# Masked attention, a gated recurrent layer, and top-2 routed expert networks

A Trainium2 kernel in raw Bass, and a series of changes to it. Each change is traced through the code, then its result is given.

The kernel runs a sequence of blocks in which each engine has its own instruction stream, and semaphores order the engines against each other. The attention and gated layers loop over `B = 32` batch entries with `skewed`, which staggers stages by a lead and rotates them over buffer slots. `route` then turns the top-2 expert choices into token lists: the vector engine builds one-hot buffers `ohhi2` and `ohlo2` for 16 columns per part, and gpsimd and the scalar engine each write one half of `rhs2`. The tensor engine accumulates four parts of 16 matmuls into `pi`, after waiting on `s_lo`, `s_rhs` and `s_tok`, and raises `s_inv` so that a slot can be reused two parts later. `experts` gathers tokens by these lists, runs `NT = 72` tiles through the expert weights and scatters the results.

## The inputs

The reference program's inputs, by name, type and shape:

~~~text
x: float32 [32, 128, 128]
ctx_1024: float32 [32, 128, 128]
mask_Bx1xSxS2_ik1: int32 [32, 1, 128, 128]
g_xattn: float32 [2]
g_ffn: float32 [2]
L0_ffn_Wg: float32 [128, 8]
L0_ffn_W1: float32 [8, 128, 512]
L0_ffn_b1: float32 [8, 512]
L0_ffn_W2: float32 [8, 512, 128]
L0_ffn_b2: float32 [8, 128]
L1_xattn_igate_w: float32 [8, 384]
L1_xattn_igate_b: float32 [8]
L1_xattn_fgate_w: float32 [8, 384]
L1_xattn_fgate_b: float32 [8]
L1_xattn_ln_scale: float32 [128]
L1_ffn_expert_tokens: float32 [8, 128]
L1_ffn_W1: float32 [8, 128, 512]
L1_ffn_b1: float32 [8, 512]
L1_ffn_W2: float32 [8, 512, 512]
L1_ffn_b2: float32 [8, 512]
L1_ffn_W3: float32 [8, 512, 128]
L1_ffn_b3: float32 [8, 128]
~~~

## The kernel

This version passes the check below. Parts that the changes do not touch are left out, as marked.

~~~python
import concourse.bass as bass
from concourse import mybir
from contextlib import ExitStack
F32 = mybir.dt.float32
F32R = mybir.dt.float32r
BF16 = mybir.dt.bfloat16
I32 = mybir.dt.int32
U32 = mybir.dt.uint32
ALU = mybir.AluOpType
ACT = mybir.ActivationFunctionType
AX = mybir.AxisListType
P = 128
B = 32
E = 8
F = 512
FC = F // P
NH0, DH0 = 16, 8
NH1, DH1 = 8, 16
TOPK = 2
NT = TOPK * B + E
UPTO = ''
LN_EPS = 1e-5
NORM_EPS = 1e-6
BIG = 1e9
CF_ID, CF_UPI, CF_IOTA, CF_P, CF_E, CF_THR, CF_J, CF_U, CF_W = 0, 128, 256, 384, 385, 641, 897, 969, 1041
CB_ID, CB_UPS, CB_ONE, CB_TRI, CB_SEL, CB_T, CB_SELM, CB_W = 0, 128, 256, 384, 512, 544, 608, 616
def constants():
    import numpy as np
    p = np.arange(P)
    cf = np.zeros((P, CF_W), np.float32)
    cf[:, CF_ID:CF_ID + P] = np.eye(P)
    cf[:, CF_UPI:CF_UPI + P] = p[:, None] <= p[None, :]
    cf[:, CF_IOTA:CF_IOTA + P] = p
    cf[:, CF_P] = p
    cf[:, CF_E:CF_E + E * B] = np.repeat(np.arange(E), B)
    cf[:, CF_THR:CF_THR + E * B] = np.tile(np.arange(B) * P, E)
# ... lines 37 to 47 left out
def wait(eng, sem, value):
    if not isinstance(value, int) or value > 0:
        eng.wait_ge(sem, value)
# ... lines 51 to 55 left out
    def __init__(self, eng, sem, i, per):
        self.eng, self.sem, self.base, self.per, self.n = eng, sem, i * (per or 0), per, 0
# ... lines 58 to 72 left out
    def end(self):
        assert self.per in (None, self.n), (self.n, self.per)
def woven(stages):
    while stages:
        stages = [st for st in stages if next(st, stages) is not stages]
def skewed(eng, n, stages, unroll=2, slots=2):
    groups = [st if isinstance(st, list) else [st] for st in stages]
    leads = [lead for group in groups for lead, _ in group]
    def issue(group, tile):
        issued = [stage(*tile(lead)) for lead, stage in group if tile(lead)]
        woven([st for st in issued if st is not None])
    def step(j):
        for group in groups:
            issue(group, lambda lead: (j + lead, (j + lead) % slots, (j + lead) // 2) if 0 <= j + lead < n else None)
    first = 2 + max(0, -min(leads))
    first += -first % unroll
    last = n - max(0, max(leads))
    last -= (last - first) % unroll
    for j in range(-max(leads), first):
        step(j)
    with eng.Fori(first // unroll, last // unroll) as jj:
        for k in range(unroll):
            for group in groups:
                issue(group, lambda lead: (unroll * jj + k + lead, (k + lead) % slots, (unroll // 2) * jj + (k + lead) // 2))
    for j in range(last, n - min(leads)):
        step(j)
def build(nc, cf_d, cb_d, x_d, ctx_d, mask_d, gx_d, gf_d, wg0_d, w01_d, b01_d, w02_d, b02_d, igw_d,
          igb_d, fgw_d, fgb_d, lns_d, tok_d, w11_d, b11_d, w12_d, b12_d, w13_d, b13_d, out_d):
    def dram(name, shape, dt=F32):
        return nc.dram_tensor(name, shape, dt).ap()
# ... lines 103 to 105 left out
    def sb(stack, name, shape, dt=F32):
        return stack.enter_context(nc.sbuf_tensor(name, shape, dt))
    def ps(stack, name, shape=(P, 512), dt=F32):
        return stack.enter_context(nc.psum_tensor(name, list(shape), dt))
    def sem(stack, name):
        return stack.enter_context(nc.semaphore(name))
# ... lines 112 to 133 left out
    def vfence(v):
        fences[0] = (fences[0] + 1) % 32
        v.memset(junk[0][:, fences[0]:fences[0] + 1], 0.0)
    def gfence(g):
        fences[1] = (fences[1] + 1) % 32
        g.tensor_tensor(junk[1][:, fences[1]:fences[1] + 1], half[:], half[:], ALU.mult)
# ... lines 140 to 146 left out
    with ExitStack() as st:
# ... lines 148 to 152 left out
        with nc.Block() as block:
            @block.sync
            def _(sp):
                sp.dma_start(cf[:], cf_d).then_inc(s_c, 16)
                sp.dma_start(cbf[:], cb_d).then_inc(s_c, 16)
                for n, bd in enumerate((b01_d, b11_d, b12_d)):
                    sp.dma_start(braw[n * E * FC:(n + 1) * E * FC, :], bd.rearrange("e (c p) -> (e c) p", p=P)).then_inc(s_b, 16)
                for to, row, arrived in ((gts[:, 0:2], gx_d, s_gt), (gts[:, 2:4], gf_d, s_gt), (lnsc[:], lns_d, s_gt),
                                         (gbias[:, 0, :], igb_d, s_small), (gbias[:, 1, :], fgb_d, s_small)):
                    sp.dma_start(to, row.rearrange("(a n) -> a n", a=1).broadcast_to([P, row.shape[0]])).then_inc(arrived, 16)
                sp.dma_start(wr[0][:], wg0_d).then_inc(s_gt, 16)
                for to, bd in zip(bout, (b02_d, b13_d)):
                    sp.dma_start(to[:], bd.rearrange("e d -> (e d)").rearrange("(a n) -> a n", a=1).broadcast_to([P, E * P])).then_inc(s_w, 16)
            @block.scalar
            def _(act):
                with nc.allow_non_contiguous_dma(reason="small weights, transposed on the way in"):
                    act.dma_start(wr[1][:], tok_d.rearrange("e d -> d e")).then_inc(s_small, 16)
                    for r in range(3):
                        act.dma_start(wgate[:, r, 0:NH1], igw_d[:, r * P:(r + 1) * P].rearrange("h d -> d h")).then_inc(s_small, 16)
                        act.dma_start(wgate[:, r, NH1:], fgw_d[:, r * P:(r + 1) * P].rearrange("h d -> d h")).then_inc(s_small, 16)
                act.wait_ge(s_gt, 4 * 16)
                nc.scalar.activation(gts[:], gts[:], ACT.Tanh).then_inc(s_t, 1)
            @block.gpsimd
            def _(g):
                g.memset(half[:], -0.5)
                g.memset(none[:], 0)
            @block.tensor
            def _(pe):
                pe.wait_ge(s_c, 32)
                pe.wait_ge(s_b, 3 * 16)
                nc.tensor.transpose(pb[:, 0:3 * E * FC], braw[:], ident[0:3 * E * FC, 0:3 * E * FC]).then_inc(s_bt, 1)
            @block.vector
            def _(v):
                v.wait_ge(s_c, 32)
                v.tensor_copy(cb[:], cbf[:])
                v.wait_ge(s_bt, 1)
                v.tensor_copy(bT[:], pb[:, 0:3 * E * FC])
                v.wait_ge(s_t, 1)
                v.tensor_scalar(lnsc[:], lnsc[:], gts[:, 1:2], None, ALU.mult)
    def router_pe_dve(st, l):
# ... lines 193 to 202 left out
        return o
    def pe_xnT(pe, o):
        def stage(i, k, h):
            pe.wait_ge(o["xn_ready"], i + 1)
            wait(pe, o["score_read"], i)
            nc.tensor.transpose(o["ps"][:, 0:P], o["xn"][:, k % 2, :], ident).then_inc(o["xn_t"], 1)
        return stage
    def pe_score(pe, o, l):
        def stage(i, k, h):
            pe.wait_ge(o["xnT_ready"], i + 1)
            nc.tensor.matmul(o["ps"][:, P:P + E], o["xnT"][:, k % 2, :], wr[l][:], start=True, stop=True).then_inc(o["score_mm"], 1)
        return stage
    def act_xnT(act, o):
        def stage(i, k, h):
            act.wait_ge(o["xn_t"], i + 1)
            nc.scalar.activation(o["xnT"][:, k % 2, :], o["ps"][:, 0:P], ACT.Copy).then_inc(o["xnT_ready"], 1)
        return stage
    def dve_top(v, o):
# ... lines 221 to 237 left out
    HR = 64
    def head_of(g, t):
        return 2 * (4 * (g // 2) + t) + g % 2
    with ExitStack() as st:
# ... lines 242 to 280 left out
        with nc.Block() as block:
            @block.sync
            def _(sp):
                def load(i, k, h):
                    wait(sp, s["mask_bits"], i - 1)
                    sp.dma_start(xs[:, bass.ds(i, 1), :], x_d[bass.ds(i, 1), :, :].rearrange("a s d -> s a d")).then_inc(s_in[k], 16)
                    sp.dma_start(cx[:, bass.ds(i, 1), :], ctx_d[bass.ds(i, 1), :, :].rearrange("a s d -> s a d")).then_inc(s_in[k], 16)
                    sp.dma_start(mk[:, k, :], mask_d[bass.ds(i, 1), :, :, :].rearrange("a b q k -> (a b q) k")).then_inc(s_in[k], 16)
                    if isinstance(i, int) and i == 4:
                        sp.dma_start(w01, w01_d.rearrange("e d f -> d e f")).then_inc(s_w, 16)
                        for e in range(E):
                            sp.dma_start(w02[:, e], w02_d[e].rearrange("(c p) d -> p c d", p=P)).then_inc(s_w, 16)
                skewed(sp, B, [(5, load), (-4, sp_xn(sp, o, 0))])
                for k in range(2):
                    sp.wait_ge(o["stored"][k], 16 * B // 2)
                sp.wait_ge(s_w, 16 * (3 + E))
                sp.wait_ge(s_small, 16 * 9)
# ... lines 298 to 330 left out
            def _(v):
# ... lines 332 to 373 left out
                    v.wait_ge(s["max_done"], 4 * i + 4)
                    wait(v, s["m_t"], i)
                    ch = Chain(v, s["m_step"], i, 3)
                    yield from ch.step(v.tensor_copy(m3[:, :, 0:8], mx[:]))
                    yield from ch.step(v.tensor_tensor(mr[:], mx[:], m3[:, :, 0:8], ALU.subtract))
                    yield from ch.step(v.tensor_copy(m3[:, :, 8:16], mr[:]))
                    ch.end()
                    v.tensor_tensor(m3[:, :, 16:24], mr[:], m3[:, :, 8:16], ALU.subtract).then_inc(s["m_ready"], 1)
                def attended(i, k, h):
                    v.wait_ge(s["out_t"], i + 1)
                    ov = pv[:].rearrange("p (n d) -> p n d", d=32)
                    ch = Chain(v, s["o_step"], i, 4)
                    yield from ch.step(v.reciprocal(rd[:], ov[:, :, DH0]))
                    for a in range(2):
                        last = v.tensor_tensor(at[:].rearrange("p (a t b) d -> p a b t d", a=2, b=2)[:, a],
                                               ov[:, 8 * a:8 * a + 8, 0:DH0].rearrange("p (b t) d -> p b t d", b=2),
                                               rd[:, 8 * a:8 * a + 8].rearrange("p (b t) -> p b t", b=2).unsqueeze(3).broadcast_to([P, 2, 4, DH0]), ALU.mult)
                    last.then_inc(s["o_read"], 1)
                    yield
# ... lines 393 to 408 left out
            def _(act):
                def operand(n, i, k):
                    act.wait_ge(s["qk_t"], 2 * i + n + 1)
                    wait(act, s["s2_done"], 4 * i - 12)
                    nc.scalar.activation((qT, kT)[n][:, k].rearrange("p a b -> p (a b)"), pqk[:], ACT.Copy).then_inc(s["qk_ready"], 1)
                def max_rows(i, k, h):
                    act.wait_ge(s["m_t"], i + 1)
                    wait(act, s["s2_done"], 4 * i - 4)
                    nc.scalar.activation(mT[:, k % 2, :], pqk[:, 0:P], ACT.Copy).then_inc(s["mT_ready"], 1)
                def exps(i, k, h):
                    for g in range(4):
                        act.wait_ge(s["s2_done"], 4 * i + g + 1)
                        if g == 0:
                            wait(act, s["av_done"], i - 1)
                        nc.scalar.activation(pr[:, k % 2, g, :], p2[g % 2][:], ACT.Exp, scale=float(DH0) ** -0.5).then_inc(s["exp_done"], 1)
                def weighted(i, k, h):
                    act.wait_ge(s["av_done"], i + 1)
                    wait(act, s["out_t"], i - 1)
                    nc.scalar.activation(ao[:, k % 2, :], po[:], ACT.Copy).then_inc(s["ao_ready"], 1)
                skewed(act, B, [(1, lambda i, k, h: operand(0, i, k)), (1, lambda i, k, h: operand(1, i, k)), (-1, exps),
                                (-5, act_xnT(act, o)), (-2, weighted), (0, max_rows)], unroll=4, slots=4)
            @block.tensor
            def _(pe):
                mm = nc.tensor.matmul
                def first(i, k, h):
                    pe.wait_ge(s["qk_ready"], 2 * i + 2)
                    pe.wait_ge(s["mask_ready"], i + 1)
                    for g in range(4):
                        wait(pe, s["max_done"], 4 * i + g - 1)
                        mm(p1[g % 2][:].rearrange("p (t k) -> p t k", t=4), identb,
                           mb[:, bass.ds(i, 1), :].broadcast_to([P, 4, P]), start=True, stop=True)
                        rows = slice(HR * (g % 2), HR * (g % 2) + HR)
                        for t in range(4):
                            last = mm(p1[g % 2][:, t * P:(t + 1) * P], qT[rows, k, 4 * (g // 2) + t, :],
                                      kT[rows, k, 4 * (g // 2) + t, :], start=False, stop=True, skip_group_check=True)
                        last.then_inc(s["s1_done"], 1)
                def turn(n, i, k):
                    pe.wait_ge(s["qx_ready" if n == 0 else "kx_ready"], i + 1)
                    wait(pe, s["qk_ready"], 2 * i + n)
                    if n == 0:
                        wait(pe, s["mT_ready"], i - 1)
                    x = (qx, kx)[n]
                    for t in range(8):
                        last = nc.tensor.transpose(pqk[:, t * P:(t + 1) * P], x[:, k % 2, 2 * t:2 * t + 2, :].rearrange("p h d -> p (h d)"), identb)
                    last.then_inc(s["qk_t"], 1)
                def turn_m(i, k, h):
                    pe.wait_ge(s["m_ready"], i + 1)
                    pe.wait_ge(s["qk_ready"], min(2 * i + 4, 2 * B) if isinstance(i, int) else 2 * i + 4)
                    nc.tensor.transpose(pqk[:, 0:P], m3[:].rearrange("p g t -> p (g t)"), identb).then_inc(s["m_t"], 1)
                def second(i, k, h):
                    pe.wait_ge(s["mT_ready"], i + 1)
                    for g in range(4):
# ... lines 461 to 470 left out
                        last.then_inc(s["s2_done"], 1)
                def weigh(i, k, h):
                    pe.wait_ge(s["exp_done"], 4 * i + 4)
                    pe.wait_ge(s["vx_ready"], i + 1)
# ... lines 475 to 478 left out
                                      pr[:, k % 2, g, t * P:(t + 1) * P], start=True, stop=True)
                    last.then_inc(s["av_done"], 1)
                def turn_out(i, k, h):
                    pe.wait_ge(s["ao_ready"], i + 1)
                    wait(pe, s["o_read"], i)
                    for g in range(4):
                        last = nc.tensor.transpose(pv[:, g * P:(g + 1) * P], ao[:, k % 2, g * P:(g + 1) * P], ident)
                    last.then_inc(s["out_t"], 1)
                skewed(pe, B, [(-6, pe_score(pe, o, 0)), (-3, turn_out), (1, lambda i, k, h: turn(0, i, k)), (0, first),
                               (1, lambda i, k, h: turn(1, i, k)), (-1, second), (-5, pe_xnT(pe, o)), (-2, weigh), (0, turn_m)],
                       unroll=4, slots=4)
    if UPTO == "A":
        return keep
    def route(l):
        with ExitStack() as st:
            def t(name, shape, dt=F32):
                return sb(st, f"{name}_r{l}", shape, dt)
            one = t("one", [P, E * B])
            oh = [t("oh0", [P, E, B]), t("oh1", [P, E, B])]
            sel = t("sel", [P, E, B], BF16)
            pre = t("pre", [P, E, B])
            tot = t("tot", [P, E, B])
# ... lines 501 to 504 left out
            slf = t("slf", [P, B, 2])
            slot = t("slot", [P, B, 2], I32)
            dsti = t("dsti", [P, NT], I32)
            unused = t("unused", [P, NT])
            hi = t("hi", [P, B, 2], I32)
            lo = t("lo", [P, B, 2], I32)
            hif, lof = t("hif", [P, B, 2]), t("lof", [P, B, 2])
            cmpj = t("cmpj", [P, NT, E])
            tef = t("tef", [P, NT])
            H = B // 2
            ohlo2 = t("ohlo", [P, 2, H, P], BF16)
            ohhi2 = t("ohhi", [P, 2, H, NT], BF16)
            rhs2 = t("rhs", [P, 2, H, 2, NT], BF16)
            srcf = t("srcf", [P, NT])
            wx = t("wx", [P, B])
            pp, pt, pi = [ps(st, f"{n}_r{l}") for n in ("pp", "pt", "pi")]
            s_st, s_sel, s_pre, s_lo, s_hi, s_rhs, s_tok, s_inv = [sem(st, f"{n}_r{l}") for n in
                ("route_step", "sel_ready", "prefix_done", "ohlo_ready", "ohhi_ready", "tile_lists_ready", "token_lists_ready", "inverse_done")]
            if l == 0:
                s_wx, s_we = sem(st, "gap_ready"), sem(st, "gap_exp")
            with nc.Block() as block:
                @block.tensor
                def _(pe):
                    pe.wait_ge(s_sel, 1)
                    se = sel[:].rearrange("p e t -> p (e t)")
                    nc.tensor.matmul(pp[:, 0:E * B], cb[:, CB_UPS:CB_UPS + P], se, start=True, stop=True)
                    nc.tensor.matmul(pt[:, 0:E * B], cb[:, CB_ONE:CB_ONE + P], se, start=True, stop=True).then_inc(s_pre, 1)
                    for part in range(TOPK * B // H):
                        pe.wait_ge(s_lo, part + 1)
                        pe.wait_ge(s_rhs, part + 1)
                        pe.wait_ge(s_tok, part + 1)
                        for m in range(H):
                            last = nc.tensor.matmul(pi[:, 0:2 * NT], ohlo2[:, part % 2, m, :], rhs2[:, part % 2, m].rearrange("p a j -> p (a j)"),
                                                    start=(part == 0 and m == 0), stop=(part == TOPK * B // H - 1 and m == H - 1))
                        last.then_inc(s_inv, 1)
                @block.gpsimd
                def _(g):
                    for part in range(TOPK * B // H):
                        g.wait_ge(s_hi, part + 1)
                        g.tensor_tensor(rhs2[:, part % 2, :, 0, :], ohhi2[:, part % 2],
                                        cb[:, CB_T + part * H:CB_T + (part + 1) * H].unsqueeze(2).broadcast_to([P, H, NT]),
                                        ALU.mult).then_inc(s_rhs, 1)
                @block.scalar
                def _(act):
                    if l == 0:
                        act.wait_ge(s_wx, 1)
                        nc.scalar.activation(wx[:], wx[:], ACT.Exp).then_inc(s_we, 1)
                    for part in range(TOPK * B // H):
                        act.wait_ge(s_hi, part + 1)
                        nc.scalar.activation(rhs2[:, part % 2, :, 1, :], ohhi2[:, part % 2], ACT.Copy, scale=cf[:, CF_P:CF_P + 1]).then_inc(s_tok, 1)
                @block.vector
                def _(v):
                    ch = Chain(v, s_st, 0, None)
                    tt, ts = v.tensor_tensor, v.tensor_scalar
                    eb = cf[:, CF_E:CF_E + E * B].rearrange("p (e t) -> p e t", e=E)
                    for k in range(2):
                        ch(tt(oh[k][:], topi[:, :, k].unsqueeze(1).broadcast_to([P, E, B]), eb, ALU.is_equal))
                    tt(sel[:], oh[0][:], oh[1][:], ALU.add).then_inc(s_sel, 1)
                    if l == 0:
                        tt(wx[:], topv[:, :, 1], topv[:, :, 0], ALU.subtract).then_inc(s_wx, 1)
                        v.wait_ge(s_we, 1)
                        ch(ts(wt[:, :, 1], wx[:], 1.0, None, ALU.add))
# ... lines 567 to 572 left out
                    ch(v.memset(one[:], 1.0))
                    v.wait_ge(s_pre, 1)
                    ch(v.tensor_copy(pre[:].rearrange("p e t -> p (e t)"), pp[:, 0:E * B]))
                    ch(v.tensor_copy(tot[:].rearrange("p e t -> p (e t)"), pt[:, 0:E * B]))
# ... lines 577 to 583 left out
                    ch(v.tensor_tensor_scan(end[:], one[:, 0:E], nte[:], 0.0, ALU.mult, ALU.add))
                    ch(tt(off[:], end[:], nte[:], ALU.subtract))
                    ch(v.scalar_tensor_tensor(off[:], off[:], float(P), exc[:, :, 0], ALU.mult, ALU.subtract))
                    ch(tt(pre[:], pre[:], exc[:], ALU.add))
                    ch(tt(pre[:], pre[:], off[:].unsqueeze(2).broadcast_to([P, E, B]), ALU.add))
                    for k in range(2):
                        ch(tt(oh[k][:], oh[k][:], pre[:], ALU.mult))
                        ch(v.tensor_reduce(slf[:, :, k], oh[k][:].rearrange("p e t -> p t e"), AX.X, ALU.add))
                    ch(v.tensor_copy(slot[:], slf[:]))
                    ch(ts(hi[:], slot[:], 7, None, ALU.arith_shift_right))
                    ch(ts(lo[:], slot[:], P - 1, None, ALU.bitwise_and))
                    ch(v.tensor_copy(hif[:], hi[:]))
                    ch(v.tensor_copy(lof[:], lo[:]))
                    lf = lof[:].rearrange("p t k -> p (t k)")
                    hf = hif[:].rearrange("p t k -> p (t k)")
                    jb = cf[:, CF_J:CF_J + NT]
                    for part in range(TOPK * B // H):
                        ms = slice(part * H, (part + 1) * H)
                        wait(v, s_inv, part - 1)
                        ohlo, ohhi = ohlo2[:, part % 2], ohhi2[:, part % 2]
                        tt(ohhi, hf[:, ms].unsqueeze(2).broadcast_to([P, H, NT]), jb.unsqueeze(1).broadcast_to([P, H, NT]),
                           ALU.is_equal).then_inc(s_hi, 1)
                        tt(ohlo, lf[:, ms].unsqueeze(2).broadcast_to([P, H, P]),
                           cf[:, CF_IOTA:CF_IOTA + P].unsqueeze(1).broadcast_to([P, H, P]), ALU.is_equal).then_inc(s_lo, 1)
                    ch(tt(cmpj[:], end[:].unsqueeze(1).broadcast_to([P, NT, E]), jb.unsqueeze(2).broadcast_to([P, NT, E]), ALU.is_le))
                    ch(v.tensor_reduce(tef[:], cmpj[:], AX.X, ALU.add))
                    ch(ts(tef[:], tef[:], float(E - 1), None, ALU.min))
                    ch(v.tensor_copy(texp[:], tef[:]))
                    v.wait_ge(s_inv, TOPK * B // H)
                    ch(ts(srcf[:], pi[:, 0:NT], float(P), None, ALU.mult))
                    ch(tt(srcf[:], srcf[:], pi[:, NT:2 * NT], ALU.add))
                    ch(ts(unused[:], srcf[:], 0.0, None, ALU.is_equal))
                    ch(tt(unused[:], unused[:], cf[:, CF_U:CF_U + NT], ALU.mult))
                    ch(tt(unused[:], unused[:], srcf[:], ALU.add))
                    ch(ts(unused[:], unused[:], float((NT - 1) * P), None, ALU.add))
                    ch(v.tensor_copy(dst[:], unused[:]))
                    ch(ts(srcf[:], srcf[:], float(-P), 0.0, ALU.add, ALU.max))
                    ch(v.tensor_copy(dsti[:], srcf[:]))
                    ch(ts(src[:], dsti[:], 8, 7, ALU.arith_shift_right, ALU.logical_shift_left))
                    ch(ts(dsti[:], dsti[:], P - 1, None, ALU.bitwise_and))
                    ch(tt(src[:], src[:], dsti[:], ALU.bitwise_or))
                    ch.end()
    route(0)
    if UPTO == "R":
        return keep
    def experts(l, hidden, w_out, fn, layer0, loads=()):
        L = len(hidden)
        with ExitStack() as st:
            ix, iy = sb(st, f"ix_f{l}", [P, 2], I32), sb(st, f"iy_f{l}", [P, 2], I32)
            xg = sb(st, f"xg_f{l}", [P, 2, P])
            act_in = [sb(st, f"in{n}_f{l}", [P, 2, (F if n else P)]) for n in range(L + 1)]
            mats = hidden + [(w_out, FC)]
            cols = [F] * L + [P]
            wb = [sb(st, f"w{n}_f{l}", [P, 2, c * cols[n]]) for n, (_, c) in enumerate(mats)]
# ... lines 638 to 649 left out
            with nc.Block() as block:
                @block.gpsimd
                def _(g):
                    def gather(i, k, h):
                        wait(g, s_t, i - 1)
                        g.tensor_tensor(ix[:, k:k + 1], src[:, bass.ds(i, 1)], none[:], ALU.add).then_inc(s_ix, 1)
                        wait_apart(g, s_ix, i + 1, gfence)
                        g.indirect_dma_start(xg[:, k, :], None, xn_d[l], bass.IndirectOffsetOnAxis(ix[:, k:k + 1], axis=0)).then_inc(s_g[k], 16)
                    def scatter(i, k, h):
                        wait_apart(g, s_y, 2 * i + 2, gfence)
                        g.indirect_dma_start(y_d[l], bass.IndirectOffsetOnAxis(iy[:, k:k + 1], axis=0), y[:, k, :], None).then_inc(s_o[k], 16)
                    skewed(g, NT, [(L + 2, gather), (-1, scatter)])
                    for k in range(2):
                        g.wait_ge(s_o[k], 16 * NT // 2)
                @block.tensor
                def _(pe):
                    mm = nc.tensor.matmul
                    def turn(i, k, h):
                        pe.wait_ge(s_g[k], 16 * (h + 1))
                        wait(pe, s_in[0], i)
                        nc.tensor.transpose(ptr[:, 0:P], xg[:, k, :], ident).then_inc(s_t, 1)
# ... lines 671 to 693 left out
                def _(act):
                    def activate(n):
                        def stage(i, k, h):
                            act.wait_ge(s_m[n], i + 1)
                            wait(act, s_m[n + 1], i - 1)
                            for f in range(FC):
                                last = nc.scalar.activation(act_in[n + 1][:, k, f * P:(f + 1) * P], pmm[n][:, f * P:(f + 1) * P], fn,
                                                            bias=bb[n][:, k, f:f + 1])
                            last.then_inc(s_in[n + 1], 1)
                        return stage
                    skewed(act, NT, [(L - n, activate(n)) for n in range(L)])
                @block.vector
                def _(v):
# ... lines 707 to 724 left out
                    def result(i, k, h):
# ... lines 726 to 728 left out
                        nc.vector.tensor_copy(iy[:, k:k + 1], dst[:, bass.ds(i, 1)]).then_inc(s_y, 1)
                    skewed(v, NT, [(L + 1, inputs)] + [(L - n + 1, weights(n)) for n in range(L + 1)] + [(0, result)], unroll=4)
                @block.sync
                def _(sp):
                    for to, frm in loads:
                        sp.dma_start(to, frm).then_inc(s_ld, 16)
                    if loads:
                        sp.wait_ge(s_ld, 16 * len(loads))
    experts(0, [(w01, 1)], w02, ACT.Relu, 0, [(w12[:, e], w12_d[e].rearrange("(c p) f -> p c f", p=P)) for e in range(E)])
    if UPTO == "F":
        return keep
    w11 = wts[:, 0:E * F].rearrange("p (e f) -> p e f", e=E)
    w13 = wts[:, E * F:2 * E * F].rearrange("p (e c d) -> p e c d", e=E, c=FC)
    stB = ExitStack()
    gall = sb(stB, "gall", [P, 2, B, NH1])
    mvx = sb(stB, "mvx", [P, B, 2])
    enm = sb(stB, "enm", [P, B, NH1])
    aT3 = sb(stB, "aT3", [96, B // 4, P], BF16)
    nT3 = sb(stB, "nT3", [96, B // 4, P], BF16)
    with ExitStack() as st:
        yg = sb(st, "yg_b", [P, 2, TOPK, P])
        tmp = sb(st, "tmp_b", [P, P])
        st6 = sb(st, "st6_b", [P, 6])
# ... lines 752 to 760 left out
        with nc.Block() as block:
            @block.sync
            def _(sp):
                sp.dma_start(w11, w11_d.rearrange("e d f -> d e f")).then_inc(s["w_in"], 16)
                for e in range(E):
                    sp.dma_start(w13[:, e], w13_d[e].rearrange("(c p) d -> p c d", p=P)).then_inc(s["w_in"], 16)
                def load(i, k, h):
                    wait(sp, s["x_added"], i - 1)
                    sp.dma_start(yg[:, k], y_d[0][bass.ds(NT * P + i * (TOPK * P), TOPK * P), :].rearrange("(n p) d -> p n d", n=TOPK)).then_inc(s_g[k], 16)
                skewed(sp, B, [(2, load)])
                sp.wait_ge(s["w_in"], 16 * (E + 1))
            @block.gpsimd
            def _(g):
                def root(i, k, h):
                    g.wait_ge(s["var_ready"], i + 1)
                    mo = mvx[:, bass.ds(i, 1), :].rearrange("p a n -> p (a n)")
                    g.tensor_tensor(mo[:, 1:2], mv[:, k, 1:2], half[:], ALU.pow)
                    g.tensor_copy(mo[:, 0:1], mv[:, k, 0:1]).then_inc(s["rstd_ready"], 1)
                skewed(g, B, [(1, root)])
# ... lines 780 to 814 left out
            def _(pe):
                def turn(i, k, h):
                    pe.wait_ge(s["xn_ready"], i + 1)
                    pe.wait_ge(s_ctx, i + 1)
                    wait(pe, s["xT_ready"], i)
                    nc.tensor.transpose(pT[:, 0:P], xn[:, k, :], ident)
                    nc.tensor.transpose(pT[:, P:2 * P], cT_in[:, k, :], ident).then_inc(s["turned"], 1)
                def gate(i, k, h):
                    pe.wait_ge(s["xT_ready"], i + 1)
                    wait(pe, s["gates_read"], i)
                    for r in range(3):
                        last = nc.tensor.matmul(pG[:, 0:2 * NH1], xT[:, k, min(r, 1), :], wgate[:, r, :], start=r == 0, stop=r == 2)
                    last.then_inc(s["gates_mm"], 1)
                skewed(pe, B, [(-1, turn), (-2, gate)])
            @block.scalar
            def _(act):
                def context(i, k, h):
                    wait(act, s["turned"], i - 1)
                    nc.scalar.activation(cT_in[:, k, :], cx[:, bass.ds(i, 1), :].rearrange("p a d -> p (a d)"), ACT.Copy).then_inc(s_ctx, 1)
                skewed(act, B, [(0, context)])
    with ExitStack() as st:
        def t(name, shape=(P, B * NH1), dt=F32):
            return sb(st, name + "_g", list(shape), dt)
        ig, fg, ab, l1, mn, lf, cs, a, ac, nac, mm_ = [t(n) for n in ("ig", "fg", "ab", "l1", "mn", "lf", "cs", "a", "ac", "nac", "mm")]
        AT = t("AT", (P, 2, P))
# ... lines 840 to 847 left out
        with nc.Block() as block:
            @block.scalar
            def _(act):
                act.wait_ge(s["abs_ready"], 1)
                nc.scalar.activation(l1[:], ab[:], ACT.Exp, scale=-1.0).then_inc(s["exp_done"], 1)
                act.wait_ge(s["exp_done"], 1)
                nc.scalar.activation(l1[:], l1[:], ACT.Ln, bias=1.0).then_inc(s["exp_done"], 1)
                act.wait_ge(s["m_ready"], 1)
                nc.scalar.activation(enm[:].rearrange("p b h -> p (b h)"), mm_[:], ACT.Exp, scale=-1.0).then_inc(s["exp_done"], 1)
            @block.vector
            def _(v):
# ... lines 859 to 867 left out
                v.wait_ge(s["exp_done"], 2)
                tt(lf[:], mn[:], l1[:], ALU.subtract).then_inc(s["lf_ready"], 1)
                v.wait_ge(s["pe_done"], 1)
                ch(v.tensor_copy(cs[:], pcs[:, 0:B * NH1]))
                tt(a[:], ig[:], cs[:], ALU.subtract).then_inc(s["a_ready"], 1)
                v.wait_ge(s["pe_done"], 2)
                for n in range(2):
                    v.tensor_tensor_scan(AT[:, n, :], one[:], paT[:, n * P:(n + 1) * P], -3e38, ALU.mult, ALU.max).then_inc(s["AT_ready"], 1)
                v.wait_ge(s["pe_done"], 3)
                ch(v.tensor_copy(ac[:], pAc[:, 0:B * NH1]))
                tt(mm_[:], cs[:], ac[:], ALU.add).then_inc(s["m_ready"], 1)
                ch(v.tensor_scalar(nac[:], ac[:], -1.0, None, ALU.mult))
                for x, to in ((a, parts), (nac, nparts)):
# ... lines 881 to 891 left out
            def _(pe):
                pe.wait_ge(s["lf_ready"], 1)
                nc.tensor.matmul(pcs[:, 0:B * NH1], cf[:, CF_UPI:CF_UPI + P], lf[:], start=True, stop=True).then_inc(s["pe_done"], 1)
                pe.wait_ge(s["a_ready"], 1)
                nc.tensor.transpose(paT[:, 0:P], a[:, 0:P], ident)
                nc.tensor.transpose(paT[:, P:2 * P], a[:, P:2 * P], ident).then_inc(s["pe_done"], 1)
                pe.wait_ge(s["AT_ready"], 2)
                nc.tensor.transpose(pAc[:, 0:P], AT[:, 0, :], ident)
                nc.tensor.transpose(pAc[:, P:2 * P], AT[:, 1, :], ident).then_inc(s["pe_done"], 1)
                pe.wait_ge(s["parts_ready"], 2)
                for n, x in enumerate((parts, nparts)):
                    for g in range(B // 4):
                        last = nc.tensor.transpose(p3[n][0:96, g * P:(g + 1) * P], x[:, g].rearrange("p t c -> p (t c)"), identb)
                    last.then_inc(s["pe_done"], 1)
    if UPTO == "G":
        return keep
    QR = 6 * DH1
    with ExitStack() as st:
        qn, qr, kr = sb(st, "qn_c", [P, P]), sb(st, "qr_c", [P, P]), sb(st, "kr_c", [P, P])
        qx = sb(st, "qx_c", [P, 2, NH1, QR], BF16)
        kx = sb(st, "kx_c", [P, 2, NH1, QR], BF16)
        vx = sb(st, "vx_c", [P, 2, NH1, 32])
        qT = sb(st, "qT_c", [QR, 2, NH1, P], BF16)
        kT = sb(st, "kT_c", [QR, 2, NH1, P], BF16)
        D = sb(st, "D_c", [P, 2, 2, 4 * P])
        C = sb(st, "C_c", [P, 2, 2, 4 * P])
# ... lines 918 to 931 left out
        with nc.Block() as block:
            @block.sync
            def _(sp):
                skewed(sp, B, [(-4, sp_xn(sp, o, 1))])
                for k in range(2):
                    sp.wait_ge(o["stored"][k], 16 * B // 2)
# ... lines 938 to 963 left out
            def _(v):
# ... lines 965 to 987 left out
                def divide(i, k, h):
# ... lines 989 to 997 left out
                    v.tensor_tensor(hh[:, k].rearrange("p (t r) d -> p r t d", r=2),
                                    ov[:, :, 0:DH1].rearrange("p (r t) d -> p r t d", r=2),
                                    rt(den[:]).unsqueeze(3).broadcast_to([P, 2, 4, DH1]), ALU.mult).then_inc(s["h_read"], 1)
                    yield
                    wait_apart(v, s["h_read"], i + 1, vfence)
# ... lines 1003 to 1025 left out
            def _(act):
                def operand(n, i, k):
                    act.wait_ge(s["qk_t"], 2 * i + n + 1)
                    wait(act, s["s_done"], 2 * i - 2)
                    nc.scalar.activation((qT, kT)[n][:, k].rearrange("p a b -> p (a b)"), pqk[0:QR, :], ACT.Copy).then_inc(s["qk_ready"], 1)
                def decays(i, k, h):
                    for r in range(2):
                        act.wait_ge(s["d_done"], 2 * i + r + 1)
                        if r == 0:
                            wait(act, s["C_ready"], 2 * i - 2)
                        nc.scalar.activation(D[:, k, r, :], pd[r][:], ACT.Exp).then_inc(s["D_ready"], 1)
                def weighted(i, k, h):
                    act.wait_ge(s["h_done"], i + 1)
                    wait(act, s["out_t"], i - 1)
                    nc.scalar.activation(ao[:, k, :], po[:, 0:2 * P], ACT.Copy).then_inc(s["ao_ready"], 1)
                def repeats(i, k, h):
                    act.wait_ge(s["k_parts"], i + 1)
                    nc.scalar.activation(kx[:, k, :, 3 * DH1:5 * DH1], kx[:, k, :, 0:2 * DH1], ACT.Copy)
                    nc.scalar.activation(kx[:, k, :, 5 * DH1:], kx[:, k, :, 0:DH1], ACT.Copy).then_inc(s["kx_ready"], 1)
                skewed(act, B, [(0, decays), (1, lambda i, k, h: operand(0, i, k)), (-1, weighted), (1, lambda i, k, h: operand(1, i, k)),
                                (-5, act_xnT(act, o)), (2, repeats)])
            @block.tensor
            def _(pe):
                mm = nc.tensor.matmul
                h4 = lambda x: x.rearrange("p (t k) -> p t k", t=4)
                def exponents(i, k, h):
                    for r in range(2):
# ... lines 1053 to 1061 left out
                        last.then_inc(s["d_done"], 1)
                def turn(n, i, k):
                    pe.wait_ge(s["qx_ready" if n == 0 else "kx_ready"], i + 1)
                    wait(pe, s["qk_ready"], 2 * i + n)
                    x = (qx, kx)[n]
                    for hd in range(NH1):
                        last = nc.tensor.transpose(pqk[0:QR, hd * P:(hd + 1) * P], x[:, k, hd, :], identb)
                    last.then_inc(s["qk_t"], 1)
                def scores(i, k, h):
                    pe.wait_ge(s["qk_ready"], 2 * i + 2)
                    for r in range(2):
# ... lines 1073 to 1075 left out
                        last.then_inc(s["s_done"], 1)
                def weigh(i, k, h):
                    pe.wait_ge(s["C_ready"], 2 * i + 2)
                    pe.wait_ge(s["vx_ready"], i + 1)
# ... lines 1080 to 1085 left out
                def turn_out(i, k, h):
                    pe.wait_ge(s["ao_ready"], i + 1)
                    wait(pe, s["h_read"], i)
                    for r in range(2):
                        last = nc.tensor.transpose(pv[:, r * P:(r + 1) * P], ao[:, k, r * P:(r + 1) * P], ident)
                    last.then_inc(s["out_t"], 1)
                skewed(pe, B, [(-6, pe_score(pe, o, 1)), (0, exponents), (-2, turn_out), (0, scores), (1, lambda i, k, h: turn(0, i, k)),
                               (-5, pe_xnT(pe, o)), (-1, weigh), (1, lambda i, k, h: turn(1, i, k))], unroll=4)
    stB.close()
    if UPTO == "B":
        return keep
    route(1)
    experts(1, [(w11, 1), (w12, FC)], w13, ACT.Gelu, 1)
    with ExitStack() as st:
        PARTS = 4
        per = B // PARTS
        yg = wts[:, 0:B * TOPK * P].rearrange("p (b n d) -> p b n d", b=B, n=TOPK)
        tmp = sb(st, "tmp_e", [P, 2, P])
        xo = wts[:, B * TOPK * P:B * TOPK * P + B * P].rearrange("p (b d) -> p b d", b=B)
        s_x, s_st = sem(st, "x_added_e"), sem(st, "step_e")
        s_g = [sem(st, f"part_in{c}") for c in range(PARTS)]
        s_o = sem(st, "out_stored")
        with nc.Block() as block:
            @block.sync
            def _(sp):
                for c in range(PARTS):
                    for b in range(c * per, (c + 1) * per, per // 2):
                        at = (NT + b * TOPK) * P
                        sp.dma_start(yg[:, b:b + per // 2].rearrange("p b n d -> p (b n) d"),
                                     y_d[1][at:at + per // 2 * TOPK * P, :].rearrange("(m p) d -> p m d", p=P)).then_inc(s_g[c], 16)
                for c in range(PARTS):
                    sp.wait_ge(s_x, (c + 1) * per)
                    sp.dma_start(out_d[c * per:(c + 1) * per].rearrange("b s d -> s b d"), xo[:, c * per:(c + 1) * per, :]).then_inc(s_o, 16)
                sp.wait_ge(s_o, 16 * PARTS)
            @block.vector
            def _(v):
                for c in range(PARTS):
                    v.wait_ge(s_g[c], 32)
                    def first(i, k, h):
                        i = i + c * per
                        wait(v, s_x, i - 1)
                        xv = xs[:, bass.ds(i, 1), :].rearrange("p a d -> p (a d)")
                        v.scalar_tensor_tensor(tmp[:, k, :], yg[:, bass.ds(i, 1), 0, :].rearrange("p a d -> p (a d)"),
                                               wt[:, bass.ds(i, 1), 0], xv, ALU.mult, ALU.add).then_inc(s_st, 1)
                    def second(i, k, h):
                        i = i + c * per
                        v.wait_ge(s_st, i + 1)
                        v.scalar_tensor_tensor(xo[:, bass.ds(i, 1), :].rearrange("p a d -> p (a d)"),
                                               yg[:, bass.ds(i, 1), 1, :].rearrange("p a d -> p (a d)"),
                                               wt[:, bass.ds(i, 1), 1], tmp[:, k, :], ALU.mult, ALU.add).then_inc(s_x, 1)
                    skewed(v, per, [(1, first), (0, second)])
    return keep
INS = ['x', 'ctx_1024', 'mask_Bx1xSxS2_ik1', 'g_xattn', 'g_ffn', 'L0_ffn_Wg', 'L0_ffn_W1', 'L0_ffn_b1', 'L0_ffn_W2', 'L0_ffn_b2',
       'L1_xattn_igate_w', 'L1_xattn_igate_b', 'L1_xattn_fgate_w', 'L1_xattn_fgate_b', 'L1_xattn_ln_scale',
       'L1_ffn_expert_tokens', 'L1_ffn_W1', 'L1_ffn_b1', 'L1_ffn_W2', 'L1_ffn_b2', 'L1_ffn_W3', 'L1_ffn_b3']
def kernel(**inputs):
# ... lines 1142 to 1147 left out
    for name, a in [("const_f32", cf), ("const_small", cb)] + [(n, np.ascontiguousarray(inputs[n])) for n in INS]:
        arrays[f"in_{name}"] = a
        args.append(nc.dram_tensor(f"in_{name}", a.shape, mybir.dt.from_np(a.dtype), kind="ExternalInput").ap())
    args.append(nc.dram_tensor("out_0", (B, P, P), F32, kind="ExternalOutput").ap())
# ... lines 1152 to 1155 left out
~~~

## The check

Each version is built for the chip and then run in the instruction-level simulator with its race detector on. The run must end, and the outputs must be finite and agree with the reference within bounds. A version can fail by a data race (a PSUM bank conflict among them), a semaphore race, a deadlock, NaN or inf, wrong values, a read of memory that it has not written, or a refusal by the build. The simulator fills memory that was never written with NaN and refuses most reads of bytes that still belong to an earlier tile.

## Change 1, to the kernel above

~~~diff
--- before.py
+++ after.py
@@ -530,20 +530,12 @@
                     nc.tensor.matmul(pp[:, 0:E * B], cb[:, CB_UPS:CB_UPS + P], se, start=True, stop=True)
                     nc.tensor.matmul(pt[:, 0:E * B], cb[:, CB_ONE:CB_ONE + P], se, start=True, stop=True).then_inc(s_pre, 1)
                     for part in range(TOPK * B // H):
-                        pe.wait_ge(s_lo, part + 1)
                         pe.wait_ge(s_rhs, part + 1)
                         pe.wait_ge(s_tok, part + 1)
                         for m in range(H):
                             last = nc.tensor.matmul(pi[:, 0:2 * NT], ohlo2[:, part % 2, m, :], rhs2[:, part % 2, m].rearrange("p a j -> p (a j)"),
                                                     start=(part == 0 and m == 0), stop=(part == TOPK * B // H - 1 and m == H - 1))
                         last.then_inc(s_inv, 1)
-                @block.gpsimd
-                def _(g):
-                    for part in range(TOPK * B // H):
-                        g.wait_ge(s_hi, part + 1)
-                        g.tensor_tensor(rhs2[:, part % 2, :, 0, :], ohhi2[:, part % 2],
-                                        cb[:, CB_T + part * H:CB_T + (part + 1) * H].unsqueeze(2).broadcast_to([P, H, NT]),
-                                        ALU.mult).then_inc(s_rhs, 1)
                 @block.scalar
                 def _(act):
                     if l == 0:
@@ -594,21 +586,24 @@
                     ch(ts(lo[:], slot[:], P - 1, None, ALU.bitwise_and))
                     ch(v.tensor_copy(hif[:], hi[:]))
                     ch(v.tensor_copy(lof[:], lo[:]))
-                    lf = lof[:].rearrange("p t k -> p (t k)")
-                    hf = hif[:].rearrange("p t k -> p (t k)")
                     jb = cf[:, CF_J:CF_J + NT]
-                    for part in range(TOPK * B // H):
-                        ms = slice(part * H, (part + 1) * H)
-                        wait(v, s_inv, part - 1)
-                        ohlo, ohhi = ohlo2[:, part % 2], ohhi2[:, part % 2]
-                        tt(ohhi, hf[:, ms].unsqueeze(2).broadcast_to([P, H, NT]), jb.unsqueeze(1).broadcast_to([P, H, NT]),
-                           ALU.is_equal).then_inc(s_hi, 1)
-                        tt(ohlo, lf[:, ms].unsqueeze(2).broadcast_to([P, H, P]),
-                           cf[:, CF_IOTA:CF_IOTA + P].unsqueeze(1).broadcast_to([P, H, P]), ALU.is_equal).then_inc(s_lo, 1)
                     ch(tt(cmpj[:], end[:].unsqueeze(1).broadcast_to([P, NT, E]), jb.unsqueeze(2).broadcast_to([P, NT, E]), ALU.is_le))
                     ch(v.tensor_reduce(tef[:], cmpj[:], AX.X, ALU.add))
                     ch(ts(tef[:], tef[:], float(E - 1), None, ALU.min))
                     ch(v.tensor_copy(texp[:], tef[:]))
+                    lf = lof[:].rearrange("p t k -> p (t k)")
+                    hf = hif[:].rearrange("p t k -> p (t k)")
+                    for part in range(TOPK * B // H):
+                        ms = slice(part * H, (part + 1) * H)
+                        wait(v, s_inv, part - 1)
+                        ohlo, ohhi, rhs = ohlo2[:, part % 2], ohhi2[:, part % 2], rhs2[:, part % 2]
+                        tt(ohhi, hf[:, ms].unsqueeze(2).broadcast_to([P, H, NT]), jb.unsqueeze(1).broadcast_to([P, H, NT]),
+                           ALU.is_equal).then_inc(s_hi, 1)
+                        ch(tt(ohlo, lf[:, ms].unsqueeze(2).broadcast_to([P, H, P]),
+                              cf[:, CF_IOTA:CF_IOTA + P].unsqueeze(1).broadcast_to([P, H, P]), ALU.is_equal))
+                        v.wait_ge(s_hi, part + 1)
+                        tt(rhs[:, :, 0, :], ohhi, cb[:, CB_T + part * H:CB_T + (part + 1) * H].unsqueeze(2).broadcast_to([P, H, NT]),
+                           ALU.mult).then_inc(s_rhs, 1)
                     v.wait_ge(s_inv, TOPK * B // H)
                     ch(ts(srcf[:], pi[:, 0:NT], float(P), None, ALU.mult))
                     ch(tt(srcf[:], srcf[:], pi[:, NT:2 * NT], ALU.add))
~~~

The change moves the gpsimd multiply into the vector engine's part loop, places that loop after the `texp` steps, and drops the tensor engine's wait on `s_lo`. Two things are to be checked: whether `s_rhs` at `part + 1` implies that `ohlo2` for that part is fully written, and whether `wait(v, s_inv, part - 1)` covers every reader of the `ohlo2`, `ohhi2` and `rhs2` slots being rewritten.

With `H` at 16 there are four parts, and the vector multiply is the instruction in the part loop that raises `s_rhs`, once per part. Ahead of it in the same part stand the `ohhi` comparison and the `ohlo` comparison. The Trainium skill, "PSUM — Partial Sum Buffer", calls the VectorE queue strict FIFO and says an increment attached to an engine instruction fires on its completion. The `ohlo` comparison goes through `ch`, whose wait on `s_st` holds the vector engine until that comparison is done, so the multiply, and with it `s_rhs` at `part + 1`, stands behind a full `ohlo2` slot. `s_tok` at `part + 1` covers the scalar half of `rhs2`.

The slot is `part % 2`. Parts 0 and 1 pass -1 and 0 to `wait`, which emits nothing, and they fill two unread slots. Part 2 needs `s_inv` at 1 and part 3 needs 2, so the matmuls of the slot's previous part are complete. Those matmuls read `ohlo2` and `rhs2`, and began after `s_rhs` and `s_tok` showed that the multiply and the copy, the readers of `ohhi2`, had finished. The scalar copy's rewrite waits for `s_hi` at `part + 1`, raised behind the same `s_inv` wait.

Verdict: it passes the check.

Result: the version passed the check.

## Change 2, on top of change 1

~~~diff
--- before.py
+++ after.py
@@ -380,6 +380,8 @@
                     ch.end()
                     v.tensor_tensor(m3[:, :, 16:24], mr[:], m3[:, :, 8:16], ALU.subtract).then_inc(s["m_ready"], 1)
                 def attended(i, k, h):
+                    for _ in range(3):
+                        yield
                     v.wait_ge(s["out_t"], i + 1)
                     ov = pv[:].rearrange("p (n d) -> p n d", d=32)
                     ch = Chain(v, s["o_step"], i, 4)
@@ -425,7 +427,7 @@
                     act.wait_ge(s["av_done"], i + 1)
                     wait(act, s["out_t"], i - 1)
                     nc.scalar.activation(ao[:, k % 2, :], po[:], ACT.Copy).then_inc(s["ao_ready"], 1)
-                skewed(act, B, [(1, lambda i, k, h: operand(0, i, k)), (1, lambda i, k, h: operand(1, i, k)), (-1, exps),
+                skewed(act, B, [(1, lambda i, k, h: operand(0, i, k)), (-1, exps), (1, lambda i, k, h: operand(1, i, k)),
                                 (-5, act_xnT(act, o)), (-2, weighted), (0, max_rows)], unroll=4, slots=4)
             @block.tensor
             def _(pe):
@@ -485,10 +487,8 @@
                         last = nc.tensor.transpose(pv[:, g * P:(g + 1) * P], ao[:, k % 2, g * P:(g + 1) * P], ident)
                     last.then_inc(s["out_t"], 1)
                 skewed(pe, B, [(-6, pe_score(pe, o, 0)), (-3, turn_out), (1, lambda i, k, h: turn(0, i, k)), (0, first),
-                               (1, lambda i, k, h: turn(1, i, k)), (-1, second), (-5, pe_xnT(pe, o)), (-2, weigh), (0, turn_m)],
-                       unroll=4, slots=4)
-    if UPTO == "A":
-        return keep
+                               (-1, second), (1, lambda i, k, h: turn(1, i, k)), (-5, pe_xnT(pe, o)), (-2, weigh),
+                               (0, turn_m)], unroll=4, slots=4)
     def route(l):
         with ExitStack() as st:
             def t(name, shape, dt=F32):
@@ -530,12 +530,20 @@
                     nc.tensor.matmul(pp[:, 0:E * B], cb[:, CB_UPS:CB_UPS + P], se, start=True, stop=True)
                     nc.tensor.matmul(pt[:, 0:E * B], cb[:, CB_ONE:CB_ONE + P], se, start=True, stop=True).then_inc(s_pre, 1)
                     for part in range(TOPK * B // H):
+                        pe.wait_ge(s_lo, part + 1)
                         pe.wait_ge(s_rhs, part + 1)
                         pe.wait_ge(s_tok, part + 1)
                         for m in range(H):
                             last = nc.tensor.matmul(pi[:, 0:2 * NT], ohlo2[:, part % 2, m, :], rhs2[:, part % 2, m].rearrange("p a j -> p (a j)"),
                                                     start=(part == 0 and m == 0), stop=(part == TOPK * B // H - 1 and m == H - 1))
                         last.then_inc(s_inv, 1)
+                @block.gpsimd
+                def _(g):
+                    for part in range(TOPK * B // H):
+                        g.wait_ge(s_hi, part + 1)
+                        g.tensor_tensor(rhs2[:, part % 2, :, 0, :], ohhi2[:, part % 2],
+                                        cb[:, CB_T + part * H:CB_T + (part + 1) * H].unsqueeze(2).broadcast_to([P, H, NT]),
+                                        ALU.mult).then_inc(s_rhs, 1)
                 @block.scalar
                 def _(act):
                     if l == 0:
@@ -898,8 +906,6 @@
                     for g in range(B // 4):
                         last = nc.tensor.transpose(p3[n][0:96, g * P:(g + 1) * P], x[:, g].rearrange("p t c -> p (t c)"), identb)
                     last.then_inc(s["pe_done"], 1)
-    if UPTO == "G":
-        return keep
     QR = 6 * DH1
     with ExitStack() as st:
         qn, qr, kr = sb(st, "qn_c", [P, P]), sb(st, "qr_c", [P, P]), sb(st, "kr_c", [P, P])
@@ -1087,8 +1093,6 @@
                 skewed(pe, B, [(-6, pe_score(pe, o, 1)), (0, exponents), (-2, turn_out), (0, scores), (1, lambda i, k, h: turn(0, i, k)),
                                (-5, pe_xnT(pe, o)), (-1, weigh), (1, lambda i, k, h: turn(1, i, k))], unroll=4)
     stB.close()
-    if UPTO == "B":
-        return keep
     route(1)
     experts(1, [(w11, 1), (w12, FC)], w13, ACT.Gelu, 1)
     with ExitStack() as st:
~~~

The change reorders the attention stages, delays `attended` by three yields, removes `UPTO` returns, and adds to `route` a gpsimd multiply and a tensor-engine wait on `s_lo`. Two things are to be checked: whether an instruction raises `s_lo` to `part + 1` for every part, and whether each part's first half of `rhs2` has one ordered writer counted once on `s_rhs`.

The vector part loop of the version it starts from stays unchanged. Its `ohhi` comparison raises `s_hi`, its multiply raises `s_rhs`, and its `ohlo` comparison goes to `ch`, built as `Chain(v, s_st, 0, None)`. None of the three raises `s_lo`, yet the tensor engine now executes `pe.wait_ge(s_lo, part + 1)` before each part's matmuls, so part 0 has no signal to pass it.

The second place breaks earlier. The added gpsimd block waits for `s_hi` at 1 and multiplies `ohhi2[:, 0]` into `rhs2[:, 0, :, 0, :]`, 16 rows of 72 columns. The vector engine also waits for `s_hi` at 1 and writes the same product into the same columns. No wait stands between these two writers, and both raise `s_rhs`, giving 8 increments where 4 parts are counted.

Both multiplies run in part 0, which needs no `s_inv`, so the second write to `rhs2` is a data race before the machine can go quiescent over `s_lo`. The two writes carry equal products, so on a chip that overlap alone would leave the same bytes; the wait on `s_lo` would still stop the kernel.

Verdict: it fails with a data race.

Result: the version failed with a data race.

~~~text
RaceCondition: Single-core race (core 0)
WRITE(rhs_r0) without proper synchronization with prior op WRITE(rhs_r0) which is Pool instruction #459, but this WRITE is only synchronized with Pool instructions through #458.
Prior Instruction I-4622 :  PL TensorTensor wait:S[ohhi_ready_r0]>=1 out=[dt.bfloat16@rhs_r0_set:[[4608, 128], [144, 16], [1, 72]]] in=[dt.bfloat16@ohhi_r0_set:[[2304, 128], [1, 1152]], dt.bfloat16@cb_set+544:[[616, 128], [1, 16], [0, 72]]] op=AluOpType.mult  update:S[tile_lists_ready_r0]++1
Current Instruction I-4715 : DVE TensorTensor wait:S[ohhi_ready_r0]>=1 out=[dt.bfloat16@rhs_r0_set:[[4608, 128], [144, 16], [1, 72]]] in=[dt.bfloat16@ohhi_r0_set:[[2304, 128], [1, 1152]], dt.bfloat16@cb_set+544:[[616, 128], [1, 16], [0, 72]]] op=AluOpType.mult  update:S[tile_lists_ready_r0]++1
~~~

## Change 3, on top of change 1

This one passes the check and is taken as given; a later change starts from it.

~~~diff
--- before.py
+++ after.py
@@ -518,8 +518,8 @@
             srcf = t("srcf", [P, NT])
             wx = t("wx", [P, B])
             pp, pt, pi = [ps(st, f"{n}_r{l}") for n in ("pp", "pt", "pi")]
-            s_st, s_sel, s_pre, s_lo, s_hi, s_rhs, s_tok, s_inv = [sem(st, f"{n}_r{l}") for n in
-                ("route_step", "sel_ready", "prefix_done", "ohlo_ready", "ohhi_ready", "tile_lists_ready", "token_lists_ready", "inverse_done")]
+            s_st, s_sel, s_pre, s_hi, s_rhs, s_tok, s_inv = [sem(st, f"{n}_r{l}") for n in
+                ("route_step", "sel_ready", "prefix_done", "ohhi_ready", "tile_lists_ready", "token_lists_ready", "inverse_done")]
             if l == 0:
                 s_wx, s_we = sem(st, "gap_ready"), sem(st, "gap_exp")
             with nc.Block() as block:
~~~

## Change 4, on top of change 3

~~~diff
--- before.py
+++ after.py
@@ -518,8 +518,8 @@
             srcf = t("srcf", [P, NT])
             wx = t("wx", [P, B])
             pp, pt, pi = [ps(st, f"{n}_r{l}") for n in ("pp", "pt", "pi")]
-            s_st, s_sel, s_pre, s_hi, s_rhs, s_tok, s_inv = [sem(st, f"{n}_r{l}") for n in
-                ("route_step", "sel_ready", "prefix_done", "ohhi_ready", "tile_lists_ready", "token_lists_ready", "inverse_done")]
+            s_st, s_sel, s_pre, s_hi, s_rhs, s_inv = [sem(st, f"{n}_r{l}") for n in
+                ("route_step", "sel_ready", "prefix_done", "ohhi_ready", "lists_ready", "inverse_done")]
             if l == 0:
                 s_wx, s_we = sem(st, "gap_ready"), sem(st, "gap_exp")
             with nc.Block() as block:
@@ -530,8 +530,7 @@
                     nc.tensor.matmul(pp[:, 0:E * B], cb[:, CB_UPS:CB_UPS + P], se, start=True, stop=True)
                     nc.tensor.matmul(pt[:, 0:E * B], cb[:, CB_ONE:CB_ONE + P], se, start=True, stop=True).then_inc(s_pre, 1)
                     for part in range(TOPK * B // H):
-                        pe.wait_ge(s_rhs, part + 1)
-                        pe.wait_ge(s_tok, part + 1)
+                        pe.wait_ge(s_rhs, 2 * part + 2)
                         for m in range(H):
                             last = nc.tensor.matmul(pi[:, 0:2 * NT], ohlo2[:, part % 2, m, :], rhs2[:, part % 2, m].rearrange("p a j -> p (a j)"),
                                                     start=(part == 0 and m == 0), stop=(part == TOPK * B // H - 1 and m == H - 1))
@@ -543,7 +542,7 @@
                         nc.scalar.activation(wx[:], wx[:], ACT.Exp).then_inc(s_we, 1)
                     for part in range(TOPK * B // H):
                         act.wait_ge(s_hi, part + 1)
-                        nc.scalar.activation(rhs2[:, part % 2, :, 1, :], ohhi2[:, part % 2], ACT.Copy, scale=cf[:, CF_P:CF_P + 1]).then_inc(s_tok, 1)
+                        nc.scalar.activation(rhs2[:, part % 2, :, 1, :], ohhi2[:, part % 2], ACT.Copy, scale=cf[:, CF_P:CF_P + 1]).then_inc(s_rhs, 1)
                 @block.vector
                 def _(v):
                     ch = Chain(v, s_st, 0, None)
~~~

The change drops `s_tok` and lets the scalar copy and the vector multiply both count on `s_rhs`, for which the tensor engine waits once at `2 * part + 2`. Two things are to be checked: whether that count can be reached only when both halves of `rhs2` for that part are written, and whether the `s_inv` wait still orders each reuse of an `ohhi2` slot after the scalar engine's read.

`H` is 16, so four parts alternate over two slots. Each part adds two increments to `s_rhs`, one from the scalar copy and one from the vector multiply, and the tensor engine's first wait is for 2. In part 1 the vector engine calls `wait(v, s_inv, part - 1)` with 0, which emits nothing. Its other waits in the loop, `v.wait_ge(s_hi, part + 1)` and that of `ch` on `s_st`, are on counts that it raises itself. It can therefore finish the multiplies of parts 0 and 1 without the scalar engine having finished a copy.

Those two multiplies alone bring `s_rhs` to 2. The wait at `2 * part + 2` then passes while `rhs2[:, 0, :, 1, :]` is unwritten, and the matmuls read it. The part 1 increment from the vector engine is not ordered after the tensor engine's wait for 2, which is a semaphore race on `s_rhs`. Part 2 is the first that is held, by `s_inv` at 1.

The second place falls with the first. `s_inv` at 1 no longer implies that the scalar copy of part 0 has read `ohhi2[:, 0]`, so part 2's comparison can overwrite that slot under the copy.

Verdict: it fails with a semaphore race.

Result: the version failed with a semaphore race.

~~~text
SemaphoreRace: DVE (I-4702) increments semaphore 151:lists_ready_r0 from 3 to 4 and is not ordered after PE (I-4544)'s wait for it >= 2, which can be met by Activation (I-4616) (incremented it to 1) and also by this update: on hardware the wait may pass after either.
~~~

## Change 5, on top of change 1

~~~diff
--- before.py
+++ after.py
@@ -518,8 +518,8 @@
             srcf = t("srcf", [P, NT])
             wx = t("wx", [P, B])
             pp, pt, pi = [ps(st, f"{n}_r{l}") for n in ("pp", "pt", "pi")]
-            s_st, s_sel, s_pre, s_lo, s_hi, s_rhs, s_tok, s_inv = [sem(st, f"{n}_r{l}") for n in
-                ("route_step", "sel_ready", "prefix_done", "ohlo_ready", "ohhi_ready", "tile_lists_ready", "token_lists_ready", "inverse_done")]
+            s_st, s_sel, s_pre, s_hf, s_hi, s_rhs, s_tok, s_inv = [sem(st, f"{n}_r{l}") for n in
+                ("route_step", "sel_ready", "prefix_done", "tiles_ready", "ohhi_ready", "tile_lists_ready", "token_lists_ready", "inverse_done")]
             if l == 0:
                 s_wx, s_we = sem(st, "gap_ready"), sem(st, "gap_exp")
             with nc.Block() as block:
@@ -536,6 +536,13 @@
                             last = nc.tensor.matmul(pi[:, 0:2 * NT], ohlo2[:, part % 2, m, :], rhs2[:, part % 2, m].rearrange("p a j -> p (a j)"),
                                                     start=(part == 0 and m == 0), stop=(part == TOPK * B // H - 1 and m == H - 1))
                         last.then_inc(s_inv, 1)
+                @block.gpsimd
+                def _(g):
+                    for part in range(TOPK * B // H):
+                        g.wait_ge(s_hi, part + 1)
+                        g.tensor_tensor(rhs2[:, part % 2, :, 0, :], ohhi2[:, part % 2],
+                                        cb[:, CB_T + part * H:CB_T + (part + 1) * H].unsqueeze(2).broadcast_to([P, H, NT]),
+                                        ALU.mult).then_inc(s_rhs, 1)
                 @block.scalar
                 def _(act):
                     if l == 0:
@@ -584,26 +591,23 @@
                     ch(v.tensor_copy(slot[:], slf[:]))
                     ch(ts(hi[:], slot[:], 7, None, ALU.arith_shift_right))
                     ch(ts(lo[:], slot[:], P - 1, None, ALU.bitwise_and))
-                    ch(v.tensor_copy(hif[:], hi[:]))
+                    v.tensor_copy(hif[:], hi[:]).then_inc(s_hf, 1)
                     ch(v.tensor_copy(lof[:], lo[:]))
+                    lf = lof[:].rearrange("p t k -> p (t k)")
+                    for part in range(TOPK * B // H):
+                        ms = slice(part * H, (part + 1) * H)
+                        wait(v, s_inv, part - 1)
+                        ohlo, ohhi, rhs = ohlo2[:, part % 2], ohhi2[:, part % 2], rhs2[:, part % 2]
+                        ch(tt(ohlo, lf[:, ms].unsqueeze(2).broadcast_to([P, H, P]),
+                              cf[:, CF_IOTA:CF_IOTA + P].unsqueeze(1).broadcast_to([P, H, P]), ALU.is_equal))
+                        v.wait_ge(s_hi, part + 1)
+                        tt(rhs[:, :, 0, :], ohhi, cb[:, CB_T + part * H:CB_T + (part + 1) * H].unsqueeze(2).broadcast_to([P, H, NT]),
+                           ALU.mult).then_inc(s_rhs, 1)
                     jb = cf[:, CF_J:CF_J + NT]
                     ch(tt(cmpj[:], end[:].unsqueeze(1).broadcast_to([P, NT, E]), jb.unsqueeze(2).broadcast_to([P, NT, E]), ALU.is_le))
                     ch(v.tensor_reduce(tef[:], cmpj[:], AX.X, ALU.add))
                     ch(ts(tef[:], tef[:], float(E - 1), None, ALU.min))
                     ch(v.tensor_copy(texp[:], tef[:]))
-                    lf = lof[:].rearrange("p t k -> p (t k)")
-                    hf = hif[:].rearrange("p t k -> p (t k)")
-                    for part in range(TOPK * B // H):
-                        ms = slice(part * H, (part + 1) * H)
-                        wait(v, s_inv, part - 1)
-                        ohlo, ohhi, rhs = ohlo2[:, part % 2], ohhi2[:, part % 2], rhs2[:, part % 2]
-                        tt(ohhi, hf[:, ms].unsqueeze(2).broadcast_to([P, H, NT]), jb.unsqueeze(1).broadcast_to([P, H, NT]),
-                           ALU.is_equal).then_inc(s_hi, 1)
-                        ch(tt(ohlo, lf[:, ms].unsqueeze(2).broadcast_to([P, H, P]),
-                              cf[:, CF_IOTA:CF_IOTA + P].unsqueeze(1).broadcast_to([P, H, P]), ALU.is_equal))
-                        v.wait_ge(s_hi, part + 1)
-                        tt(rhs[:, :, 0, :], ohhi, cb[:, CB_T + part * H:CB_T + (part + 1) * H].unsqueeze(2).broadcast_to([P, H, NT]),
-                           ALU.mult).then_inc(s_rhs, 1)
                     v.wait_ge(s_inv, TOPK * B // H)
                     ch(ts(srcf[:], pi[:, 0:NT], float(P), None, ALU.mult))
                     ch(tt(srcf[:], srcf[:], pi[:, NT:2 * NT], ALU.add))
~~~

The change replaces `s_lo` by `s_hf`, raised by the `hif` copy, adds a gpsimd multiply into `rhs2`, and moves the vector part loop, without its `ohhi` comparison, ahead of the `cmpj` steps. Two things are to be checked: whether an instruction writes `ohhi2` and raises `s_hi` to `part + 1` for every part, and whether each part's first half of `rhs2` has one ordered writer counted once on `s_rhs`.

The diff deletes the comparison `tt(ohhi, hf[:, ms]...` together with its `.then_inc(s_hi, 1)`. What remains in the vector loop is the `ohlo` comparison, handed to `ch` on `s_st`, and the multiply, which raises `s_rhs`. The `hif` copy raises `s_hf`, a different semaphore, and the new gpsimd block raises `s_rhs`. So `s_hi` stays at 0 and `ohhi2` has lost its writer.

Part 0 then closes as follows. gpsimd parks at `g.wait_ge(s_hi, part + 1)`, needing 1. The scalar engine parks at `act.wait_ge(s_hi, part + 1)`, needing 1, so `s_tok` stays at 0. The vector engine issues the `ohlo` comparison and parks at `v.wait_ge(s_hi, part + 1)`, so neither multiply runs and `s_rhs` stays at 0. The tensor engine parks at `pe.wait_ge(s_rhs, part + 1)`, and `s_inv` stays at 0. Every engine of the loop is parked: a deadlock.

The second place is faulty too: gpsimd and the vector engine both multiply into `rhs2[:, part % 2, :, 0, :]` with no wait between them, and both count on `s_rhs`. That race is not reached, because both stop at `s_hi` first.

Verdict: it deadlocks.

Result: the version deadlocked.

~~~text
DeadlockException: Deadlock detected!
simulate(): machine quiescent with 15 timeline(s) still parked — deadlock:
  The program has branches, so an instruction said to be still to come may never run.
  Core 0: PL is stuck at I-4618 (TensorTensor, kernel.py:543): ohhi_ready_r0 (Sem151) is 0 and must be >= 1. Nothing found on this core add
~~~
